# Windowed and global attention combined with a routed expert layer

A Trainium2 kernel in raw Bass, and a series of changes to it. Each change is traced through the code, then its result is given.

The kernel is raw Bass: one step list per section (`FIRST`, `BODY`, `LAST`) is walked by the tensor, scalar, vector and Pool engines, while the sync queue runs its own loop of loads and stores. `FIRST` prepares batch 0 and fills the constant buffers, `BODY` is walked for b = 0, 1, 2 and `LAST` for b = 3. Eight PSUM banks are shared, six of them as two rings of three, and each has a `filled` and an `emptied` semaphore whose thresholds come from the class `At`. Further semaphores order the SBUF buffers, such as `xl_ready` for the split input, `fills_ready` for the Pool fills and `fold_ready` for `causal` and `foldsel`. On the Pool queue, `pool.drain()` separates instructions that must not overlap across its cores.

## The inputs

The reference program's inputs, by name, type and shape:

~~~text
L0_attn_x: float32 [4, 1024, 128]
L0_attn_w_qkv: float32 [128, 384]
L0_attn_b_qkv: float32 [384]
L0_attn_w_out: float32 [128, 128]
L0_attn_b_out: float32 [128]
L0_ffn_gate_w: float32 [16, 128]
L0_ffn_gate_bias: float32 [16]
L0_ffn_Wg: float32 [16, 64, 128]
L0_ffn_Wu: float32 [16, 64, 128]
L0_ffn_Wd: float32 [16, 128, 64]
L0_ffn_Ws_g: float32 [128, 128]
L0_ffn_Ws_u: float32 [128, 128]
L0_ffn_Ws_d: float32 [128, 128]
~~~

## The kernel

This version passes the check below. Parts that the changes do not touch are left out, as marked.

~~~python
import itertools
from contextlib import ExitStack
import concourse.bass as bass
from concourse import mybir
F32 = mybir.dt.float32
F32R = mybir.dt.float32r
F16 = mybir.dt.float16
BF16 = mybir.dt.bfloat16
ALU = mybir.AluOpType
ACT = mybir.ActivationFunctionType
AX_X = mybir.AxisListType.X
P = 128
B, S, D = 4, 1024, 128
H, HD = 16, 8
HG = H // 4
HEADS = (1, 2, 3, 0)
GHEADS = 4
GLOBAL = HG - 1
WINDOW = 32
BLK = 32
NBLK = S // BLK
CH = 512
NCH = S // CH
TPC = CH // P
NT = S // P
BPC = CH // BLK
LOC = CH // (2 * BLK)
E, TOPK, NGRP, TOPG = 16, 4, 4, 2
I = 64
EP = E // 2
NUP = EP + 1
ROUTE_SCALE = 2.5
LN_EPS = 1e-5
Q_SCALE = float(HD) ** -0.5
QTR = 256
ATT, EXP = (0, 1, 2), (3, 4, 5)
ACC, Y = 6, 7
BANKS = 8
LAG_PV = 4
LAG_DOWN = 3
NPROB = 8
NHID = 5
NWT = 3
SPLIT_PAIR = 6
MAX_BEFORE = 1
MAX_BEHIND = 2
# ... lines 47 to 49 left out
ROUTE_PARTS = 7
C32 = {"ident": 128, "vmask": HG * BLK, "eye32": BLK, "onerow": 1, "lower": NGRP * NGRP, "win": 2 * BLK, "win0": 2 * BLK}
C16 = {"q_a": HG * P, "q_b": HG * P, "k_a": HG * P, "k_b": HG * P, "negmax": P, "eye": P}
CBF = {"identb": 128, "win": CH, "win0": CH}
def fields(sizes):
    at, out = 0, {}
    for name, n in sizes.items():
        out[name] = (at, at + n)
        at += n
    return out, at
def global_tiles():
    return [(j, h, c, max(P * j, CH * c), CH * (c + 1) - max(P * j, CH * c))
            for c in range(NCH) for j in range(TPC * (c + 1)) for h in range(GHEADS)]
def global_max_tiles():
    return [(j, c, min(CH, BLK * (j + 1) - CH * c)) for j in range(NBLK) for c in range(j // BPC + 1)]
GT, GM = global_tiles(), global_max_tiles()
CUT = GHEADS * TPC
MAX_CUT = BPC
SCORES = [NBLK // LOC] * (HG - 1) + [len(GT)]
SCORES_BEFORE = [sum(SCORES[:g]) for g in range(HG + 1)]
MAXES = [NBLK // LOC] * (HG - 1) + [len(GM)]
COST = {"up": 1920, "down": 860, "q": 640, "k": 2688, "v": 350, "vn": 860, "qsel": 516, "ksel": 516,
# ... lines 72 to 74 left out
COLUMN = {"score": 0.54, "max": 0.9, "pv": 0.6}
PAUSES = {"pads": 10, "maxdone": 2500, "global0": 2500, "global1": 2500, "xT": 450, "q": 1547, "qk": 2600,
          "route": 450, "cwT": 1116, "out": 2, "z": 1750, "experts": 3, "second": 3, "routing": 3, "values": 3,
          "rest": 1275, "ctx": 5, "early": 2486}
def pause(name):
    return ("pause", PAUSES[name])
def cost(s):
    kind = s[0]
    if kind == "pause":
        return s[1]
    if kind in COLUMN and s[1] == GLOBAL:
        return 60 + (GM if kind == "max" else GT)[s[2]][-1] * COLUMN[kind]
    return COST.get(kind, 0)
def merged(a, b):
    at_a, at_b = sum(map(cost, a)) or 1, sum(map(cost, b)) or 1
    out, i, done_a, done_b = [], 0, 0, 0
    for step in a:
        while i < len(b) and (done_b + cost(b[i]) / 2) / at_b <= done_a / at_a:
            done_b += cost(b[i])
            out.append(b[i])
            i += 1
        out.append(step)
        done_a += cost(step)
    return out + b[i:]
WEIGHT_TILES = [("weights", kind, lo, min(lo + 4, NUP)) for kind in range(3) for lo in range(0, NUP, 4)]
def prepare_steps():
    return ([("xT", 0), ("xT", 1), pause("xT"), ("gate",)]
            + merged([pause("q"), ("q", 0), ("k", 0), ("q", 1), ("k", 1), pause("qk")] + heads_ready(0) + [pause("route")],
                     [pause("routing")] + [("route", i) for i in range(ROUTE_PARTS)]))
def value_steps():
    return [step for c in range(NCH) for step in [("vn", c)] + [("v", c, i) for i in range(4)]]
def heads_ready(g):
    maxes = [("max", g, n) for n in range(MAXES[g])]
    half = MAX_CUT if g == GLOBAL else MAXES[g] // 2
    return ([("qsel", g, c) for c in range(NCH)] + [("ksel", g, c) for c in range(NCH)] + [("pads", g), pause("pads")]
            + maxes[:half] + [("maxdone", g, 0), ("kpads", g)] + maxes[half:] + [("maxdone", g, 1)])
def operands(g):
    return [("qfull", g, c) for c in range(NCH)]
def run_steps(g, first=0, last=None):
    out, last = [], SCORES[g] if last is None else last
    for n in range(first, last + LAG_PV):
        if n < last:
            out.append(("score", g, n))
        if n >= first + LAG_PV:
            out.append(("pv", g, n - LAG_PV))
    return out
def expert_steps(c):
    out = []
    for t in range(NUP + LAG_DOWN):
        if 1 <= t <= NUP:
            out.append(("times", c, t - 1))
        if t < NUP:
            out.append(("up", c, t))
        if t >= LAG_DOWN:
            out.append(("down", c, t - LAG_DOWN))
    return out
def gate_steps(c):
    return [("z", c), pause("z"), ("z2", c)]
FIRST_EXPERTS = expert_steps(0) + gate_steps(0)
SPLIT = FIRST_EXPERTS.index(("up", 0, SPLIT_PAIR))
def output_steps():
    return [("ctx", 1, 0), pause("ctx"), ("ctx", 1, 1), ("proj", 0), ("mul", 0), ("proj", 1), ("mul", 1), ("outT", 0), ("outT", 1)]
def batch_steps(more):
    local = operands(0) + ([("stats",)] if more else [])
    for g in range(GLOBAL - 1):
        if more and g == 1:
            local += [("ln", 0), ("ln", 1)]
        local += merged(run_steps(g), heads_ready(g + 1) + [pause("maxdone")] + operands(g + 1)) + [("norm", g, 0)]
# ... lines 143 to 159 left out
class Section:
    def __init__(self, steps):
# ... lines 162 to 164 left out
        for s in steps:
            if s[0] == "down" and s[2] == 0:
                self.place[("y", s[1])] = (Y, self.fills[Y], self.empties[Y])
            if s[0] == "z":
                self.add(("z", s[1]), Y, 0)
            if s[0] == "pv" and s[2] == 0:
                self.add(("acc", s[1], 0), ACC, 0)
            if s == ("pv", GLOBAL, CUT):
                self.add(("acc", GLOBAL, 1), Y, 0)
            if s[0] in ("pv", "down", "norm", "z", "z2", "ln", "stats", "pads", "kpads", "maxdone", "ctx", "route", "times",
                        "mul", "setup", "fill", "ones", "pause"):
                continue
            ahead = s[0] in ("qsel", "ksel", "max") and s[1] == 0
            ring = EXP if s[0] in ("up", "weights", "xT", "q", "k", "gate") or ahead else ATT
            parts = [s] if s[0] != "up" else [s + (x,) for x in ("weight", "gate", "up") if x != "weight" or s[2] < EP]
# ... lines 180 to 182 left out
    def add(self, tile, bank, signalled):
        self.place[tile] = (bank, self.fills[bank], self.empties[bank])
        self.fills[bank] += signalled
        self.empties[bank] += 1
FIRST = Section([("stats",), ("fill", 0), ("ln", 0), ("ln", 1), ("setup",), ("small",)]
                + merged(prepare_steps(), [("fill", 1)] + WEIGHT_TILES) + [("vbias",), ("ones",)]
                + [("cwT", c) for c in range(NCH)] + merged(value_steps(), FIRST_EXPERTS[:SPLIT]))
BODY = Section(batch_steps(True))
LAST = Section(batch_steps(False))
class At:
    def __init__(self, section, b):
        self.section, self.b, self.steps = section, b, section.steps
        self.next = 0 if section is FIRST else b + 1
    def of(self, step):
        return self.next if step in FIRST_EXPERTS[:SPLIT] else self.b
    def bank(self, tile):
        return self.section.place[tile][0]
    def filled(self, tile):
        bank, fills, _ = self.section.place[tile]
        if self.section is FIRST:
            return fills + 1
        return self.b * BODY.fills[bank] + (FIRST.fills[bank] + fills + 1)
    def free(self, tile):
        bank, _, empties = self.section.place[tile]
        if self.section is FIRST:
            return empties + 1
        return self.b * BODY.empties[bank] + (FIRST.empties[bank] + empties + 1)
    def taken(self, tile):
        return self.free(tile) + 1
def build(nc, x, w_qkv, b_qkv, w_out, b_out, gate_w, gate_bias, Wg, Wu, Wd, Ws_g, Ws_u, Ws_d,
          c32, c16, out):
    with ExitStack() as ctx:
        def sb(name, shape, dt=F32):
            return ctx.enter_context(nc.sbuf_tensor(name, shape, dt))
        def sem(name):
            return ctx.enter_context(nc.semaphore(name))
        banks = [ctx.enter_context(nc.psum_tensor(f"bank{i}", [P, CH], F32)) for i in range(BANKS)]
# ... lines 220 to 223 left out
        def const32(name):
            return k32[:, f32at[name][0]:f32at[name][1]]
        def const16(name, g=0):
            return k16[:, f16at[name][0] + g * P:f16at[name][0] + (g + 1) * P]
        def constbf(name):
            return kbf[:, bfat[name][0]:bfat[name][1]]
# ... lines 230 to 266 left out
        vbd = sb("vbd", [P, NBLK, GLOBAL, 2 * BLK])
        vg = sb("vg", [P, NT, GHEADS, BLK])
        sums = sb("sums", [P, CH])
        foldsel = sb("foldsel", [P, 2 * BLK])
        causal = sb("causal", [P, P], BF16)
        qtmp = sb("qtmp", [P, S], F16)
        qpad = sb("qpad", [P, NBLK, 4, BLK], F16)
# ... lines 274 to 313 left out
        vn_hi_ready = sem("vn_hi_ready")
        fold_ready = sem("fold_ready")
        sums_ready = sem("sums_ready")
        cw_hi_ready = sem("cw_hi_ready")
        small_loaded = sem("small_loaded")
        weights_loaded = [sem(f"{name}_loaded") for name in ("gates", "ups", "downs")]
        fills_ready = sem("fills_ready")
        rec_ready = sem("rec_ready")
        small_ready = sem("small_ready")
        x_loaded = sem("x_loaded")
        xres_loaded = sem("xres_loaded")
        var_ready = sem("var_ready")
        pow_ready = sem("pow_ready")
        xn_ready = sem("xn_ready")
        xh_ready = sem("xh_ready")
        xl_ready = sem("xl_ready")
        lo_ready = sem("lo_ready")
        cw_ready = sem("cw_ready")
        qpad_ready = sem("qpad_ready")
        kpad_ready = sem("kpad_ready")
        max_ready = sem("max_ready")
        maxd_ready = sem("maxd_ready")
        pv_done = sem("pv_done")
        down_done = sem("down_done")
        tz_ready = sem("tz_ready")
        z2_ready = sem("z2_ready")
        ctx_ready = sem("ctx_ready")
        hid_ready = sem("hid_ready")
        tanh_ready = sem("tanh_ready")
        o_ready = sem("o_ready")
        stored = [sem(f"stored{c}") for c in range(NCH)]
        x_v = x.rearrange("b (t p) d -> b p t d", p=P)
        out_v = out.rearrange("b (t p) d -> b p t d", p=P)
        def chunk(c):
            return slice(CH * c, CH * (c + 1))
        def sections(eng, walk):
            walk(At(FIRST, 0))
            for b in range(B - 1):
                walk(At(BODY, b))
            walk(At(LAST, B - 1))
        def all_taken(eng, at, tiles, own=None):
            last = {at.bank(tile): tile for tile in tiles}
            for bank, tile in last.items():
                if bank != own:
                    eng.wait_ge(emptied[bank], at.taken(tile))
        block = ctx.enter_context(nc.Block())
        @block.sync
        def _(sp):
            sp.dma_start(xin[:], x_v[0]).then_inc(x_loaded, 16)
            sp.dma_start(wqkv[:], w_qkv).then_inc(wqkv_loaded, 16)
            for k, (w, ws) in enumerate(((Wg, Ws_g), (Wu, Ws_u))):
                sp.dma_start(stage[:, k, 0:EP, :], w.rearrange("(t e) i h -> (e i) t h", e=2)).then_inc(weights_loaded[k], 16)
                sp.dma_start(stage[:, k, EP, :], ws).then_inc(weights_loaded[k], 16)
            sp.dma_start(k16[:], c16).then_inc(k16_loaded, 16)
            sp.dma_start(stage[:, 2, 0:EP, :].rearrange("h t (e i) -> h (t e) i", e=2),
                         Wd.rearrange("e h i -> h e i")).then_inc(weights_loaded[2], 16)
            sp.dma_start(stage[:, 2, EP, :], Ws_d).then_inc(weights_loaded[2], 16)
            def of_batch(v, b):
                return v[b] if isinstance(b, int) else v[bass.ds(b, 1)].rearrange("a p t d -> p (a t) d")
            def batch(at):
                b = at.b
                if at.section is BODY:
                    sp.wait_ge(xl_ready, NCH * b + NCH)
                    sp.dma_start(xin[:], of_batch(x_v, b + 1)).then_inc(x_loaded, 16)
                for c in range(NCH):
                    sp.wait_ge(stored[c], 16 * b + 16)
                sp.dma_start(xres[:], of_batch(x_v, b)).then_inc(xres_loaded, 16)
                for c in range(NCH):
                    sp.wait_ge(emptied[at.bank(("outT", c))], at.taken(("outT", c)))
                    sp.dma_start(of_batch(out_v, b)[:, TPC * c:TPC * (c + 1), :], xres[:, TPC * c:TPC * (c + 1), :])\
                        .then_inc(stored[c], 16)
            for b in range(B - 1):
                batch(At(BODY, b))
            batch(At(LAST, B - 1))
            for c in range(NCH):
                sp.wait_ge(stored[c], 16 * (B + 1))
        @block.tensor
        def _(pe):
            def fill(at, tile):
                pe.wait_ge(emptied[at.bank(tile)], at.free(tile))
                return banks[at.bank(tile)]
            def done(at, tile, ins):
                ins.then_inc(filled[at.bank(tile)], 1)
            def parts3(ps, w_hi, w_lo, x_hi, x_lo):
                pe.matmul(ps[:], w_hi, x_hi, start=True, stop=False)
                pe.matmul(ps[:], w_lo, x_hi, start=False, stop=False)
                return pe.matmul(ps[:], w_hi, x_lo, start=False, stop=True)
            def quarters(t, spans):
                out = []
                for j, q0, col, cols in spans:
                    q = q0
                    while q < q0 + cols:
                        to = min(q0 + cols, (q // QTR + 1) * QTR)
                        out.append((t, j, q // QTR, q, col + q - q0, to - q))
                        q = to
                return out
            def walk(at):
                b, opened = at.b, set()
                for s in at.steps:
                    kind = s[0]
                    if kind == "weights":
                        if s[2] == 0:
                            pe.wait_ge(weights_loaded[s[1]], 2 * 16)
                        ps = fill(at, s)
                        for i in range(s[2], s[3]):
                            ins = pe.transpose(ps[:, P * (i - s[2]):P * (i - s[2] + 1)], stage[:, s[1], i, :], ident)
                        done(at, s, ins)
                    elif kind == "small":
                        pe.wait_ge(k32_loaded, 16)
# ... lines 423 to 438 left out
                    elif kind in ("q", "k"):
                        c, w = s[1], "qk".index(kind)
                        if kind == "q":
                            pe.wait_ge(xl_ready, at.next * NCH + (c + 1))
                            if at.section is FIRST and c == 0:
                                pe.wait_ge(small_ready, 2)
                        ps = fill(at, s)
# ... lines 446 to 463 left out
                    elif kind == "gate":
                        tiles = [("xT", i) for i in range(NCH)] + ([("small",)] if at.section is FIRST else [])
                        all_taken(pe, at, tiles, at.bank(s))
                        ps = fill(at, s)
# ... lines 468 to 478 left out
                    elif kind in ("qsel", "ksel", "qfull"):
                        g, c = s[1], s[2]
                        of = b if g else at.next
                        w = 1 if kind == "ksel" else 0
                        if at.section is FIRST and c == 0 and kind == "qsel":
                            pe.wait_ge(k16_loaded, 16)
                        if g == 0 and c == 0 and kind == "qsel":
                            pe.wait_ge(lo_ready, of * 2 * NCH + 2 * NCH)
                        if kind == "qfull":
# ... lines 488 to 498 left out
                    elif kind == "max":
                        g, n = s[1], s[2]
                        of = b if g else at.next
                        if n == 0:
                            if at.section is FIRST:
                                pe.wait_ge(consts_ready, 1)
                            pe.wait_ge(qpad_ready, of * HG + (g + 1))
# ... lines 506 to 526 left out
                    elif kind == "score":
                        g, n = s[1], s[2]
                        if n == 0 and g != GLOBAL:
                            all_taken(pe, at, [("qfull", g, i) for i in range(NCH)], at.bank(s))
                        elif g == GLOBAL and n in (0, CUT):
                            all_taken(pe, at, [("qfull", g, int(n == CUT))], at.bank(s))
                        if n == 0 and g != GLOBAL:
                            pe.wait_ge(kpad_ready, b * GLOBAL + (g + 1))
                        if n == 0 and g == GLOBAL:
                            pe.wait_ge(fold_ready, 1)
                        ps = fill(at, s)
                        if g == GLOBAL:
# ... lines 539 to 542 left out
                            if diag:
                                ins = pe.matmul(ps[:, 0:P], constbf("identb"), causal[:], start=False, stop=True,
                                                skip_group_check=True)
                        else:
# ... lines 547 to 555 left out
                    elif kind == "pv":
                        g, n = s[1], s[2]
                        half = int(g == GLOBAL and n >= CUT)
                        total = ("acc", g, half)
                        if n == CUT * half:
# ... lines 561 to 563 left out
                        if g == GLOBAL:
# ... lines 565 to 568 left out
                            for m in range(n - GHEADS + 1, n + 1):
                                j, h, c, q0, cols = GT[m]
                                ins = pe.matmul(acc[BLK * h:BLK * (h + 1), q0 - CH * c:q0 - CH * c + cols], vg[:, j, h, :],
                                                prob[:, (SCORES_BEFORE[g] + m) % NPROB, 0:cols],
                                                start=(j == 0), stop=False, skip_group_check=True)
# ... lines 574 to 600 left out
                    elif kind == "up":
                        c, t = s[1], s[2]
                        x_hi, x_lo = xh[:, chunk(c)], xl[:, chunk(c)]
                        first = c == 0 and t == 0
                        for x in ("gate", "up", "weight") if first else ("weight", "gate", "up"):
                            if x == "weight" and t < EP:
                                if first:
                                    all_taken(pe, at, [("cwT", i) for i in range(NCH)])
# ... lines 609 to 636 left out
        def _(act):
# ... lines 638 to 643 left out
            def walk(at):
                b = at.b
                for s in at.steps:
# ... lines 647 to 688 left out
                                act.wait_ge(hid_ready, of * NCH * EP + (iw - NWT + 1))
                            act.activation(wrow[:, iw % NWT, :], banks[at.bank(weight)][:], ACT.Copy)\
                                .then_inc(emptied[at.bank(weight)], 1)
                        continue
                    if kind == "z":
                        c = s[1]
                        act.wait_ge(emptied[Y], at.taken(("z", c)))
                        act.activation(tz[:], z[:, chunk(c)], ACT.Tanh, scale=0.5).then_inc(tz_ready, 1)
                        continue
                    if kind == "norm":
                        g, c = s[1], s[2]
                        done = SCORES_BEFORE[g] + CUT if g == GLOBAL and c == 0 else SCORES_BEFORE[g + 1]
                        act.wait_ge(pv_done, b * SCORES_BEFORE[HG] + done)
                        acc, heads = banks[at.bank(("acc", g, c))], slice(32 * HEADS[g], 32 * HEADS[g] + 32)
                        if g == GLOBAL:
                            act.activation(sums[:], acc[:], ACT.Copy).then_inc(sums_ready, 1)
                            act.sem_inc(emptied[at.bank(("acc", g, c))], 1)
                            continue
                        for u in range(2):
                            for part, to in enumerate((ctxT, denT)):
                                r = 64 * u + 32 * part
                                ins = act.activation(to[heads, :].rearrange("p (v u q) -> p u v q", u=2, q=QTR)[:, u],
                                                     acc[r:r + 32, :].rearrange("p (v q) -> p v q", q=QTR), ACT.Copy)
                        ins.then_inc(emptied[at.bank(("acc", g, c))], 1)
                        continue
                    if kind == "fold":
                        c, heads = s[1], slice(32 * HEADS[GLOBAL], 32 * HEADS[GLOBAL] + 32)
                        act.wait_ge(filled[at.bank(s)], at.filled(s))
                        act.activation(denT[heads, chunk(c)], banks[at.bank(s)][BLK:2 * BLK, :], ACT.Copy)
                        act.activation(ctxT[heads, chunk(c)], banks[at.bank(s)][0:BLK, :], ACT.Copy)\
                            .then_inc(emptied[at.bank(s)], 1)
                        continue
                    if kind in ("vn", "cwT"):
                        act.wait_ge(filled[at.bank(s)], at.filled(s))
                        if kind == "vn":
                            tile = banks[at.bank(s)][:].rearrange("p (t d) -> p t d", d=D)
                            act.activation(vn_hi[:], tile[:, :, BLK:D], ACT.Copy)
                            if at.section is FIRST and s[1] == 0:
                                act.wait_ge(fills_ready, 2)
                            act.activation(vg[:, TPC * s[1]:TPC * (s[1] + 1), :, 0:HD],
                                           tile[:, :, 0:BLK].rearrange("p t (h d) -> p t h d", d=HD), ACT.Copy).then_inc(vn_hi_ready, 1)
                        else:
                            act.activation(cwT[0:E, chunk(s[1])], banks[at.bank(s)][0:E, :], ACT.Copy).then_inc(cw_hi_ready, 1)
                        continue
                    if kind not in ("xT", "q", "k", "gate", "qsel", "ksel", "qfull", "score", "proj"):
                        continue
                    ps, freed = banks[at.bank(s)], emptied[at.bank(s)]
                    act.wait_ge(filled[at.bank(s)], at.filled(s))
                    if kind == "q" and at.section is FIRST and s[1] == 0:
                        act.wait_ge(emptied[at.bank(("small",))], at.taken(("small",)))
                    if kind == "xT":
                        act.activation(xT[:, chunk(s[1])], ps[:], ACT.Copy).then_inc(freed, 1)
                    elif kind in ("q", "k"):
                        w, c = "qk".index(kind), s[1]
                        scale, bias = (Q_SCALE, bq[:]) if kind == "q" else (1.0, bk)
                        if c:
                            act.wait_ge(lo_ready, at.next * 2 * NCH + (2 * c + w - 1))
                        act.activation(qkf[:, w, :], ps[:], ACT.Identity, bias=bias, scale=scale)
                        act.activation(qkh[:, w, chunk(c)], ps[:], ACT.Identity, bias=bias, scale=scale).then_inc(freed, 1)
                    elif kind == "gate":
                        act.activation(th[:].rearrange("p t e -> p (t e)"), ps[:, 0:NT * E], ACT.Tanh, scale=0.5)\
                            .then_inc(freed, 1)
                    elif kind == "qsel":
                        act.activation(qtmp[:, chunk(s[2])], ps[:], ACT.Copy).then_inc(freed, 1)
                    elif kind == "ksel":
                        act.activation(kall[:, s[1] % 2, chunk(s[2])], ps[:], ACT.Identity, bias=const32("onerow"))\
                            .then_inc(freed, 1)
                    elif kind == "qfull":
                        act.activation(qall[:, s[1] % 2, chunk(s[2])], ps[:], ACT.Copy).then_inc(freed, 1)
                    elif kind == "score":
                        g, n = s[1], s[2]
                        t = SCORES_BEFORE[g] + n
                        cols = GT[n][-1] if g == GLOBAL else CH
                        if t >= NPROB:
                            act.wait_ge(pv_done, b * SCORES_BEFORE[HG] + (t - NPROB + 1))
                        act.activation(prob[:, t % NPROB, 0:cols], ps[:, 0:cols], ACT.Exp).then_inc(freed, 1)
# ... lines 765 to 768 left out
        def _(dve):
            def credits():
                for r in emptied:
                    dve.sem_inc(r, 1)
                for st in stored:
                    dve.sem_inc(st, 16)
                dve.memset(ones_row[:], 1.0).then_inc(small_ready, 1)
                dve.memset(qpad[:], 0.0)
            def setup():
                dve.wait_ge(wqkv_loaded, 16)
                dve.tensor_copy(wqk_hi[:], wqkv[:, 0:2 * D])
                dve.drain()
                dve.tensor_tensor(wqk_lo[:], wqkv[:, 0:2 * D], wqk_hi[:].bitcast(F32), ALU.subtract)\
                    .then_inc(small_ready, 1)
            def tt(out_, a, b_, op):
                return dve.tensor_tensor(out_, a, b_, op)
            def ts(out_, a, s1, s2, op0, op1=None):
                return dve.tensor_scalar(out_, a, s1, s2, op0, op1) if op1 else dve.tensor_scalar(out_, a, s1, s2, op0)
            def routing(part):
                def over(a, shape, axis):
                    return a.unsqueeze(axis).broadcast_to(shape)
                NG = [P, NT, NGRP, NGRP]
# ... lines 791 to 869 left out
            def walk(at):
                b = at.b
                if at.section is FIRST:
                    credits()
                for s in at.steps:
# ... lines 875 to 924 left out
                    elif kind == "fill":
                        dve.memset(kpad[:, s[1]], 0.0)
                        if s[1] == 1:
                            dve.wait_ge(fills_ready, 1)
                            dve.tensor_copy(cwT[:], k96)
                    elif kind == "setup":
# ... lines 931 to 956 left out
                    elif kind == "times":
# ... lines 958 to 962 left out
                        tt(hid[:, i % NHID, :], hid[:, i % NHID, :], banks[at.bank(up)][:], ALU.mult)\
                            .then_inc(emptied[at.bank(up)], 1)
                    elif kind == "weights" and s[1] == 2:
                        continue
                    elif kind in ("weights", "small", "vbias", "vn", "v", "cwT", "max", "outT"):
# ... lines 968 to 979 left out
                            ts(bs[:], ps[:, 0:1], bo, 0.5, ALU.add, ALU.mult).then_inc(freed, 1)
                        elif kind == "vn":
                            dve.wait_ge(vn_hi_ready, at.next * NCH + s[1] + 1)
                            tt(vn_lo[:], ps[:].rearrange("p (t d) -> p t d", d=D)[:, :, BLK:D], vn_hi[:].bitcast(F32), ALU.subtract)\
                                .then_inc(freed, 1)
                        elif kind == "v":
                            c, i = s[1], s[2]
                            tt(vbd[:].rearrange("p (t i) g c -> p i t g c", i=4)[:, i, TPC * c:TPC * (c + 1), :, 0:BLK],
                               ps[:, 0:TPC * GLOBAL * BLK].rearrange("p (j g c) -> p j g c", j=TPC, g=GLOBAL),
                               vmask[:, 0:GLOBAL].unsqueeze(1).broadcast_to([P, TPC, GLOBAL, BLK]), ALU.mult).then_inc(freed, 1)
                        elif kind == "cwT":
                            c = s[1]
                            dve.wait_ge(cw_hi_ready, at.next * NCH + c + 1)
                            tt(cwT[32:32 + E, chunk(c)], ps[0:E, :], cwT[0:E, chunk(c)].bitcast(F32), ALU.subtract).then_inc(freed, 1)
                        elif kind == "max":
                            g, n = s[1], s[2]
                            if g == GLOBAL:
                                j, c, cols = GM[n]
                                ins = dve.tensor_reduce(mxp[:, c, j:j + 1], ps[:, 0:cols], AX_X, ALU.max)
                            else:
                                ins = dve.tensor_reduce(mxp[:, 0, LOC * n:LOC * (n + 1)],
                                                        ps[:].rearrange("p (j q) -> p j q", q=2 * BLK), AX_X, ALU.max)
                            ins.then_inc(freed, 1)
                        elif kind == "outT":
                            c = s[1]
                            dve.wait_ge(xres_loaded, b * 16 + 16)
                            tt(xres[:, TPC * c:TPC * (c + 1), :], xres[:, TPC * c:TPC * (c + 1), :],
                               ps[:].rearrange("p (t d) -> p t d", d=D), ALU.add).then_inc(freed, 1)
            sections(dve, walk)
        @block.gpsimd
        def _(pool):
            def walk(at):
                b = at.b
                if at.section is FIRST:
                    pool.memset(half[:], -0.5)
                    pool.memset(pre[:], 0.0)
                    pool.memset(k96, 0.0).then_inc(fills_ready, 1)
                    pool.memset(causal[:], 0.0)
                    pool.memset(vg[:], 0.0)
                    pool.drain()
                    pool.memset(vg[:, :, :, HD:2 * HD], 1.0).then_inc(fills_ready, 1)
                    pool.drain()
                for s in at.steps:
                    kind = s[0]
                    if kind == "ones":
                        pool.drain()
                        for h in range(1, P // BLK):
                            pool.memset(causal[BLK * h:BLK * (h + 1), 0:BLK * h], -1e30)
                            pool.drain()
                        pool.wait_ge(k32_loaded, 16)
                        for h in range(P // BLK):
                            r = slice(BLK * h, BLK * (h + 1))
                            pool.tensor_copy(causal[r, r], const32("win")[r, 0:BLK])
                            pool.drain()
                        heads = ident.rearrange("p (h d) -> p h d", d=BLK)
                        for part in range(2):
                            ins = pool.tensor_copy(foldsel[:, BLK * part:BLK * (part + 1)].rearrange("p (h d) -> p h d", d=HD),
                                                   heads[:, :, HD * part:HD * (part + 1)])
                        ins.then_inc(fold_ready, 1)
                        continue
                    if kind == "stats":
                        pool.wait_ge(var_ready, at.next + 1)
                        pool.tensor_tensor(y0[:], ve[:], half[:], ALU.pow).then_inc(pow_ready, 1)
                    elif kind == "xT":
                        c = s[1]
                        pool.wait_ge(xh_ready, at.next * NCH + (c + 1))
                        pool.tensor_tensor(xl[:, chunk(c)], xT[:, chunk(c)], xh[:, chunk(c)].bitcast(F32), ALU.subtract)\
                            .then_inc(xl_ready, 1)
                    elif kind in ("q", "k"):
                        w, c = "qk".index(kind), s[1]
                        pool.wait_ge(emptied[at.bank(s)], at.taken(s))
                        pool.tensor_tensor(qkl[:, w, chunk(c)], qkf[:, w, :], qkh[:, w, chunk(c)], ALU.subtract)\
                            .then_inc(lo_ready, 1)
                    elif kind == "maxdone":
                        g, c = s[1], s[2]
                        if g == GLOBAL and c == 1:
                            pool.wait_ge(max_ready, b + 1)
                        else:
                            tile = ("max", g, MAX_CUT - 1 if g == GLOBAL else MAXES[g] // 2 * (c + 1) - 1)
                            pool.wait_ge(emptied[at.bank(tile)], at.taken(tile))
                        blocks = slice(BPC * c, BPC * (c + 1))
                        pool.tensor_tensor(maxd[:, blocks, :], mxp[:, 0, blocks].unsqueeze(2).broadcast_to([P, BPC, BLK]),
                                           const32("eye32").unsqueeze(1).broadcast_to([P, BPC, BLK]), ALU.mult)\
                            .then_inc(maxd_ready, 1)
                    elif kind == "times" and s[2] < EP:
                        c, t = s[1], s[2]
                        up, weight = ("up", c, t, "up"), ("up", c, t, "weight")
                        i, iw = NUP * c + t, EP * c + t
                        pool.wait_ge(emptied[at.bank(weight)], at.taken(weight))
                        pool.wait_ge(emptied[at.bank(up)], at.taken(up))
                        pool.tensor_tensor(hid[:, i % NHID, :], hid[:, i % NHID, :], wrow[:, iw % NWT, :], ALU.mult)\
# ... lines 1071 to 1082 left out
_INS = ["L0_attn_x", "L0_attn_w_qkv", "L0_attn_b_qkv", "L0_attn_w_out", "L0_attn_b_out", "L0_ffn_gate_w",
        "L0_ffn_gate_bias", "L0_ffn_Wg", "L0_ffn_Wu", "L0_ffn_Wd", "L0_ffn_Ws_g", "L0_ffn_Ws_u", "L0_ffn_Ws_d"]
_OUTS = [((B, S, D), "float32")]
def constants():
    import numpy as np
    rows, cols = np.arange(P)[:, None], np.arange(P)[None, :]
    head, r = rows // BLK, rows % BLK
    f32 = {
        "ident": rows == cols,
        "vmask": np.tile(head == np.arange(BLK)[None, :] // HD, (1, HG)),
        "eye32": r == np.arange(BLK)[None, :],
        "onerow": r == 3 * HD,
    }
    f32 |= {
        "lower": np.tile((np.arange(NGRP)[None, :] < np.arange(NGRP)[:, None]).reshape(1, -1), (P, 1)),
    }
    feature_head, dim = rows // HD, rows % HD
    def select(g, groups):
        out = np.zeros((P, P), bool)
        for part in groups:
            out |= cols == (feature_head - 4 * g) * BLK + part * HD + dim
        return out & (feature_head // 4 == g)
    f16 = {name: np.concatenate([select(g, groups) for g in HEADS], 1)
           for name, groups in (("q_a", (0, 2)), ("q_b", (1,)), ("k_a", (0, 1)), ("k_b", (2,)))}
    f16["eye"] = rows == cols
    f16["negmax"] = -1.0 * (cols == head * BLK + 3 * HD)
    c = np.arange(2 * BLK)[None, :]
    inside = (c >= r) & (c <= r + WINDOW)
    f32 |= {"win": np.where(inside, 0.0, -1e30), "win0": np.where(inside & (c >= BLK), 0.0, -1e30)}
    def packed(parts, sizes, dtype):
        return np.concatenate([np.asarray(parts[n]).astype(dtype) for n in sizes], 1)
    return {"c32": packed(f32, C32, np.float32),
            "c16": packed(f16, C16, np.float16)}
def kernel(**inputs):
    import numpy as _np
    import concourse.bacc as _bacc
    from concourse import mybir as _mybir
    from concourse.bass_utils import run_bass_kernel_spmd as _run
    nc = _bacc.Bacc("TRN2", target_bir_lowering=False, num_devices=1)
    arrays, args = {}, []
    for name, a in [(n, _np.ascontiguousarray(inputs[n])) for n in _INS] + list(constants().items()):
        arrays[f"in_{name}_dram"] = a
        args.append(nc.dram_tensor(f"in_{name}_dram", a.shape, _mybir.dt.from_np(a.dtype), kind="ExternalInput").ap())
    for i, (shape, dtype) in enumerate(_OUTS):
        dt = _mybir.dt.from_np(_np.dtype(dtype))
        args.append(nc.dram_tensor(f"out_{i}_dram", shape, dt, kind="ExternalOutput").ap())
# ... lines 1129 to 1133 left out
~~~

## The check

Each version is built for the chip and then run in the instruction-level simulator with its race detector on. The run must end, and the outputs must be finite and agree with the reference within bounds. A version can fail by a data race (a PSUM bank conflict among them), a semaphore race, a deadlock, NaN or inf, wrong values, a read of memory that it has not written, or a refusal by the build. The simulator fills memory that was never written with NaN and refuses most reads of bytes that still belong to an earlier tile.

## Change 1, to the kernel above

~~~diff
--- before.py
+++ after.py
@@ -348,7 +348,7 @@
             return slice(CH * c, CH * (c + 1))
         def sections(eng, walk):
             walk(At(FIRST, 0))
-            for b in range(B - 1):
+            with eng.Fori(0, B - 1) as b:
                 walk(At(BODY, b))
             walk(At(LAST, B - 1))
         def all_taken(eng, at, tiles, own=None):
@@ -382,7 +382,7 @@
                     sp.wait_ge(emptied[at.bank(("outT", c))], at.taken(("outT", c)))
                     sp.dma_start(of_batch(out_v, b)[:, TPC * c:TPC * (c + 1), :], xres[:, TPC * c:TPC * (c + 1), :])\
                         .then_inc(stored[c], 16)
-            for b in range(B - 1):
+            with sp.Fori(0, B - 1) as b:
                 batch(At(BODY, b))
             batch(At(LAST, B - 1))
             for c in range(NCH):
@@ -1030,7 +1030,6 @@
                         for h in range(P // BLK):
                             r = slice(BLK * h, BLK * (h + 1))
                             pool.tensor_copy(causal[r, r], const32("win")[r, 0:BLK])
-                            pool.drain()
                         heads = ident.rearrange("p (h d) -> p h d", d=BLK)
                         for part in range(2):
                             ins = pool.tensor_copy(foldsel[:, BLK * part:BLK * (part + 1)].rearrange("p (h d) -> p h d", d=HD),
~~~

The batch loops of all engines become hardware loops through `Fori`, and the `pool.drain()` after each diagonal `tensor_copy` into `causal` is removed. Two things are to be checked: whether every semaphore threshold and DMA slice built from `b` keeps its right value when `b` is a loop register, and whether `fold_ready`, raised by the last `foldsel` copy, implies that every `causal` block has landed before the tensor engine reads it.

`of_batch` tests `isinstance(b, int)`; a register takes the `bass.ds(b, 1)` branch, whose rearranged view has the same [128, 8, 128] shape as `v[b]`. Outside `FIRST`, `filled` and `free` are `self.b` times a constant plus a constant, and each trip raises a bank by `BODY.fills` or `BODY.empties`. The trips are b = 0, 1, 2, and `LAST` keeps the integer 3. Thresholds and slices hold.

In `ones`, four copies into `causal[r, r]` read 32 partitions of `const32("win")` each, and then the first `foldsel` copy reads `ident`, another field of `k32`, on all 128. The cores take an instruction's partitions 16 at a time, counted from its first one. The copy for h = 1 starts at partition 32 and occupies cores 0 and 1, so core 0 reads partitions 32-47. In the 128-partition copy those partitions belong to core 2.

Core 2 has no share in the 32-row copies. The Trainium skill's GPSIMD page says that a core starts the next instruction once its own share is finished. With no drain between, cores 0 and 2 can read the same partitions of `k32` together, a data race. `fold_ready` is raised by the second `foldsel` copy and cannot order the first.

Verdict: it fails with a data race.

Result: the version failed with a data race.

~~~text
RaceCondition: Serialization hazard (Pool instruction with Q7 core 0 reading SBUF partitions 32-47 then Pool instruction with Q7 core 2 reading SBUF partitions 32-47): the earlier instruction is Pool instruction #25 and engine Pool is only synchronized with Pool instructions through #23 when the current instruction issues; two Q7 cores both reading, or both writing, the same 16 SBUF partitions at the same time can corrupt data and hang the Pool engine (seen on trn2 hardware). Make the Pool engine wait for the earlier instruction's completion before it issues the current one.
Earlier instruction:
I-5202 :  PL TensorCopy out=[dt.bfloat16@causal_set+4128:[[128, 32], [1, 32]]] in=[dt.float32@k32_set+14161:[[433, 32], [1, 32]]] 
Current instruction:
[cut]
~~~

## Change 2, to the kernel above

~~~diff
--- before.py
+++ after.py
@@ -348,7 +348,7 @@
             return slice(CH * c, CH * (c + 1))
         def sections(eng, walk):
             walk(At(FIRST, 0))
-            for b in range(B - 1):
+            with eng.Fori(0, B - 1) as b:
                 walk(At(BODY, b))
             walk(At(LAST, B - 1))
         def all_taken(eng, at, tiles, own=None):
@@ -382,7 +382,7 @@
                     sp.wait_ge(emptied[at.bank(("outT", c))], at.taken(("outT", c)))
                     sp.dma_start(of_batch(out_v, b)[:, TPC * c:TPC * (c + 1), :], xres[:, TPC * c:TPC * (c + 1), :])\
                         .then_inc(stored[c], 16)
-            for b in range(B - 1):
+            with sp.Fori(0, B - 1) as b:
                 batch(At(BODY, b))
             batch(At(LAST, B - 1))
             for c in range(NCH):
@@ -723,8 +723,6 @@
                         if kind == "vn":
                             tile = banks[at.bank(s)][:].rearrange("p (t d) -> p t d", d=D)
                             act.activation(vn_hi[:], tile[:, :, BLK:D], ACT.Copy)
-                            if at.section is FIRST and s[1] == 0:
-                                act.wait_ge(fills_ready, 2)
                             act.activation(vg[:, TPC * s[1]:TPC * (s[1] + 1), :, 0:HD],
                                            tile[:, :, 0:BLK].rearrange("p t (h d) -> p t h d", d=HD), ACT.Copy).then_inc(vn_hi_ready, 1)
                         else:
@@ -1014,23 +1012,20 @@
                     pool.memset(half[:], -0.5)
                     pool.memset(pre[:], 0.0)
                     pool.memset(k96, 0.0).then_inc(fills_ready, 1)
-                    pool.memset(causal[:], 0.0)
-                    pool.memset(vg[:], 0.0)
-                    pool.drain()
-                    pool.memset(vg[:, :, :, HD:2 * HD], 1.0).then_inc(fills_ready, 1)
                     pool.drain()
                 for s in at.steps:
                     kind = s[0]
                     if kind == "ones":
+                        pool.memset(vg[:], 0.0)
+                        pool.memset(causal[:], 0.0)
                         pool.drain()
+                        pool.memset(vg[:, :, :, HD:2 * HD], 1.0)
                         for h in range(1, P // BLK):
                             pool.memset(causal[BLK * h:BLK * (h + 1), 0:BLK * h], -1e30)
-                            pool.drain()
                         pool.wait_ge(k32_loaded, 16)
                         for h in range(P // BLK):
                             r = slice(BLK * h, BLK * (h + 1))
                             pool.tensor_copy(causal[r, r], const32("win")[r, 0:BLK])
-                            pool.drain()
                         heads = ident.rearrange("p (h d) -> p h d", d=BLK)
                         for part in range(2):
                             ins = pool.tensor_copy(foldsel[:, BLK * part:BLK * (part + 1)].rearrange("p (h d) -> p h d", d=HD),
~~~

The batch loops become `Fori` loops, the `vg` and `causal` fills move into the `ones` step with fewer drains, and the second `fills_ready` increment and its wait are removed. Two things are to be checked: whether the fills of `causal` and `vg` have all landed when `fold_ready` is raised, and whether the scalar engine's `vn` copies into `vg` are ordered after `pool.memset(vg[:], 0.0)`.

In `ones`, one drain follows the two zero fills. After it come the 1.0 fill of `vg`, three `-1e30` memsets, four diagonal copies and two `foldsel` copies, with no further drain. The `vg` fill and the `foldsel` copies span 128 partitions, while the `causal` instructions after that drain span 32 each. So cores 0 and 2 can both write, and later both read, partitions 32-47. `fold_ready` on the last copy does not separate these pairs, and that is one fault.

The scalar engine's `vn` copy writes `vg[:, TPC * s[1]:TPC * (s[1] + 1), :, 0:HD]` after a single wait in that step, on `filled` of its bank. The tensor engine reaches `vn` after its `xl_ready` waits in `q`, but Pool raises `xl_ready` in `xT`, before `ones`. The only increment inside `ones` is `fold_ready`. The tensor engine awaits it at a `GLOBAL` score, and `FIRST` contains no score step.

Nothing therefore orders `pool.memset(vg[:], 0.0)` before the copy for c = 0, and the memset covers the same columns. This is a data race on `vg`, and it fails the version whatever becomes of the undrained instructions.

Verdict: it fails with a data race.

Result: the version failed with a data race.

~~~text
RaceCondition: Single-core race (core 0)
WRITE(vg) without proper synchronization with prior op WRITE(vg) which is Pool instruction #18, but this WRITE is only synchronized with Pool instructions through #15.
Prior Instruction I-5188 :  PL Memset out=[dt.float32@vg_set:[[1024, 128], [1, 1024]]] mode=Const constant=0 
Current Instruction I-2864 : ACT Activation out=[dt.float32@vg_set:[[1024, 128], [32, 16], [1, 8]]] in=[dt.float32@bank1_set:[[512, 128], [128, 4], [1, 32]], 0, 1, 0] func=ActivationFunctionType.Copy  update:S[vn_hi_ready]++1
~~~

## Change 3, to the kernel above

~~~diff
--- before.py
+++ after.py
@@ -348,7 +348,7 @@
             return slice(CH * c, CH * (c + 1))
         def sections(eng, walk):
             walk(At(FIRST, 0))
-            for b in range(B - 1):
+            with eng.Fori(0, B - 1) as b:
                 walk(At(BODY, b))
             walk(At(LAST, B - 1))
         def all_taken(eng, at, tiles, own=None):
@@ -382,7 +382,7 @@
                     sp.wait_ge(emptied[at.bank(("outT", c))], at.taken(("outT", c)))
                     sp.dma_start(of_batch(out_v, b)[:, TPC * c:TPC * (c + 1), :], xres[:, TPC * c:TPC * (c + 1), :])\
                         .then_inc(stored[c], 16)
-            for b in range(B - 1):
+            with sp.Fori(0, B - 1) as b:
                 batch(At(BODY, b))
             batch(At(LAST, B - 1))
             for c in range(NCH):
@@ -1022,10 +1022,12 @@
                 for s in at.steps:
                     kind = s[0]
                     if kind == "ones":
+                        pool.memset(vg[:], 0.0)
+                        pool.memset(causal[:], 0.0)
                         pool.drain()
+                        pool.memset(vg[:, :, :, HD:2 * HD], 1.0)
                         for h in range(1, P // BLK):
                             pool.memset(causal[BLK * h:BLK * (h + 1), 0:BLK * h], -1e30)
-                            pool.drain()
                         pool.wait_ge(k32_loaded, 16)
                         for h in range(P // BLK):
                             r = slice(BLK * h, BLK * (h + 1))
~~~

The batch loops become `Fori` loops, and the `ones` step fills `vg` and `causal` again, without a drain after each `-1e30` memset. Two things are to be checked: whether the scalar engine's `vn` copies into `vg` are ordered after the fills in `ones`, given where `fills_ready` reaches 2, and whether the `-1e30` memsets and the diagonal copies into `causal` touch disjoint bytes.

`fills_ready` gets its two increments before Pool enters `for s in at.steps`: one on the memset of `k96`, one on the first 1.0 fill of `vg`. The scalar engine's `act.wait_ge(fills_ready, 2)` is therefore satisfied before `ones` begins. Its other wait, `filled`, leads through the tensor engine back to `xl_ready`, which Pool raises in `xT`, also before `ones`. Inside `ones` the only increment is `fold_ready`, awaited at a `GLOBAL` score, and `FIRST` has no score step.

So the new `pool.memset(vg[:], 0.0)` and the first `vn` copy into `vg[:, 0:4, :, 0:8]` are unordered writes of the same bytes. The memset can erase values already copied. This is a data race on `vg`.

The `-1e30` memset for h writes columns 0 to 32h - 1 of its rows and the diagonal copy writes columns 32h to 32h + 31, so these are disjoint. A second fault stands beside them: the 128-partition 1.0 fill runs undrained into the 32-row memsets, letting cores 2 and 0 write partitions 32-47 together. The race on `vg` fails the version without it.

Verdict: it fails with a data race.

Result: the version failed with a data race.

~~~text
RaceCondition: Single-core race (core 0)
WRITE(vg) without proper synchronization with prior op WRITE(vg) which is Pool instruction #21, but this WRITE is only synchronized with Pool instructions through #18.
Prior Instruction I-5193 :  PL Memset out=[dt.float32@vg_set:[[1024, 128], [1, 1024]]] mode=Const constant=0 
Current Instruction I-2865 : ACT Activation wait:S[fills_ready]>=2 out=[dt.float32@vg_set:[[1024, 128], [32, 16], [1, 8]]] in=[dt.float32@bank1_set:[[512, 128], [128, 4], [1, 32]], 0, 1, 0] func=ActivationFunctionType.Copy  update:S[vn_hi_ready]++1
~~~

## Change 4, to the kernel above

~~~diff
--- before.py
+++ after.py
@@ -348,7 +348,7 @@
             return slice(CH * c, CH * (c + 1))
         def sections(eng, walk):
             walk(At(FIRST, 0))
-            for b in range(B - 1):
+            with eng.Fori(0, B - 1) as b:
                 walk(At(BODY, b))
             walk(At(LAST, B - 1))
         def all_taken(eng, at, tiles, own=None):
@@ -382,7 +382,7 @@
                     sp.wait_ge(emptied[at.bank(("outT", c))], at.taken(("outT", c)))
                     sp.dma_start(of_batch(out_v, b)[:, TPC * c:TPC * (c + 1), :], xres[:, TPC * c:TPC * (c + 1), :])\
                         .then_inc(stored[c], 16)
-            for b in range(B - 1):
+            with sp.Fori(0, B - 1) as b:
                 batch(At(BODY, b))
             batch(At(LAST, B - 1))
             for c in range(NCH):
@@ -723,8 +723,6 @@
                         if kind == "vn":
                             tile = banks[at.bank(s)][:].rearrange("p (t d) -> p t d", d=D)
                             act.activation(vn_hi[:], tile[:, :, BLK:D], ACT.Copy)
-                            if at.section is FIRST and s[1] == 0:
-                                act.wait_ge(fills_ready, 2)
                             act.activation(vg[:, TPC * s[1]:TPC * (s[1] + 1), :, 0:HD],
                                            tile[:, :, 0:BLK].rearrange("p t (h d) -> p t h d", d=HD), ACT.Copy).then_inc(vn_hi_ready, 1)
                         else:
~~~

The batch loops become `Fori` loops, and the scalar engine no longer waits for `fills_ready` to reach 2 before its first `vn` copy into `vg`. Two things are to be checked: whether semaphore thresholds computed from a register `b` match the increments of each iteration, and whether another chain of waits, such as one through `pow_ready`, orders the Pool memsets of `vg` before that copy.

Pool raises `xl_ready` twice for each batch that a section prepares, and the sync queue waits for `NCH * b + NCH`, which is 2, 4, 6 for b = 0, 1, 2. `stored[c]` starts from a credit of 16 and gains 16 per store, against waits of `16 * b + 16`. Bank thresholds grow by `BODY.fills` or `BODY.empties` per trip, exactly what one walk of `BODY` adds. `of_batch` has a register branch with the same shape. These thresholds and slices hold.

Pool issues `pool.memset(vg[:], 0.0)`, a drain, the 1.0 fill and a second drain, all before its step loop. The Trainium skill's PSUM page says that a drain waits for the engine to go fully idle. Pool's `xT` instructions follow and raise `xl_ready`, and the tensor engine waits for 1 and 2 of it in `q`.

The `q` steps precede `("vn", 0)` in `FIRST`, so the tensor engine fills the `vn` bank only after both waits. The scalar engine waits for that `filled` count before it writes `vg`. The chain runs from the drained fills to the copy, without `fills_ready`; the one remaining printed wait on it asks for 1.

Verdict: it passes the check.

Result: the version passed the check.

## Change 5, on top of change 4

~~~diff
--- before.py
+++ after.py
@@ -723,6 +723,8 @@
                         if kind == "vn":
                             tile = banks[at.bank(s)][:].rearrange("p (t d) -> p t d", d=D)
                             act.activation(vn_hi[:], tile[:, :, BLK:D], ACT.Copy)
+                            if at.section is FIRST and s[1] == 0:
+                                act.wait_ge(fills_ready, 2)
                             act.activation(vg[:, TPC * s[1]:TPC * (s[1] + 1), :, 0:HD],
                                            tile[:, :, 0:BLK].rearrange("p t (h d) -> p t h d", d=HD), ACT.Copy).then_inc(vn_hi_ready, 1)
                         else:
~~~

The scalar engine again waits for `fills_ready` to reach 2 before its first copy into `vg`, in the first section only. Two things are to be checked: whether both Pool increments of `fills_ready` can occur without depending on anything the scalar engine does after that wait, and whether the second increment implies that `pool.memset(vg[:], 0.0)` and the memset of ones have both landed.

The memset of `k96` carries the first `then_inc(fills_ready, 1)` and the 1.0 fill of `vg` the second. Both stand before Pool's `for s in at.steps`, and between them are only two memsets and a drain. `FIRST` opens with `stats`, so the first printed semaphore wait that Pool reaches is on `var_ready`, after both. The increments thus need nothing from the scalar engine. The wait asks for 2, the two increments supply 2, and the guard `at.section is FIRST and s[1] == 0` lets it appear once, so no circle can form.

`pool.memset(vg[:], 0.0)` is followed by `pool.drain()`, and only then is the 1.0 fill issued, so the zeros have landed before it starts. The Trainium skill's PSUM page says that an increment attached to an engine instruction fires on its completion. A count of 2 requires this second increment, so both fills of `vg` have landed.

No later Pool line in `ones` writes `vg`; that step writes `causal` and `foldsel`, with its drains kept. The copy for c = 1 follows the same wait in the scalar engine's order and writes tiles 4 to 7. Both copies into `vg` in `FIRST` are thus ordered after the fills.

Verdict: it passes the check.

Result: the version passed the check.
